# Pre-layernorm graph convolution with batch norm, leaky ReLU and residual add

A Trainium2 kernel in raw Bass, and a series of changes to it. Each change is traced through the code, then its result is given.

The kernel walks the 512 by 512 tiles of `adj` row group by row group, in an order that `make_schedule` fixes before any instruction is emitted. ACT and DVE sum each tile's rows for the degrees, Pool scales each `y` group by `dinv` at the diagonal use and splits it into `ysplit`, and PE transposes a tile, which ACT and DVE split into `hi` and `lo`, and multiplies it into one of two `acc` banks. Lower tiles are used when they arrive, a band of upper tiles waits in `keep`, the diagonal tile waits in `diag`, and the other upper tiles pass through `ring` again later. Each chain of products is closed over three stages: in the first ACT evacuates the bank, in the second PE folds the halves into `m0` and DVE adds them to `z` and scales finished rows, and in the third PE transposes finished rows into `m0`, DVE takes batch statistics and ACT copies them back to `z`. Explicit semaphores order the engines, and the tail applies the affine, leaky ReLU, transposes back and adds `x`.

## The reference

~~~python
import numpy as np
import jax
import jax.numpy as jnp
def _softmax(x, axis=-1):
    return jax.nn.softmax(x, axis=axis)
def _gelu(x):
    return jax.nn.gelu(x, approximate=True)
def _silu(x):
    return jax.nn.silu(x)
def _sigmoid(x):
    return jax.nn.sigmoid(x)
def _layernorm(x, axis=-1, eps=1e-05):
    m = jnp.mean(x, axis=axis, keepdims=True)
    v = jnp.var(x, axis=axis, keepdims=True)
    return (x - m) / jnp.sqrt(v + eps)
def _scatter_add(tgt, idx, src, axis=0):
    return tgt.at[idx].add(src)
def _segment_sum(src, seg, n):
    return jax.ops.segment_sum(src, seg, n)
kernel_name = 'mk_adj_preln_d1_adj_r2_1d6a3f'
def setup_inputs(seed: int=0):
    np.random.seed(seed)
    _w = jnp.asarray
    def _rec_inputs():
        import jax
        import jax.numpy as jnp
        _gk = jax.random.key(seed)
        x = 0.0002141 + 1 * jax.random.normal(jax.random.fold_in(_gk, 1), (8192, 64), jnp.float32)
        _a = jax.random.bernoulli(jax.random.fold_in(_gk, 2), 0.000976562, (8192, 8192))
        _a = jnp.logical_or(_a, jnp.eye(8192, dtype=bool))
        _af = _a.astype(jnp.float32)
        _af = _af * jax.random.uniform(jax.random.fold_in(_gk, 3), (8192, 8192), jnp.float32, 0.05, 1)
        adj = _af
        return (x, adj)
    x, adj = _rec_inputs()
    def _L0_gnn_setup():
        import jax, jax.numpy as jnp
        import numpy as np
        N = 6144
        D_IN = 64
        D_OUT = 64
        BN_EPS = 1e-05
        LEAKY_SLOPE = 0.01
        def _normalize_adj(A):
            n = A.shape[0]
            idx = jnp.arange(n)
            A = A.at[idx, idx].add(1.0)
            d = jax.lax.rsqrt(A.sum(axis=1))
            return d[:, None] * A * d[None, :]
        key = jax.random.key(seed)
        k_h, k_w, k_b, k_a = jax.random.split(key, 4)
        H = jax.random.normal(k_h, (N, D_IN), dtype=jnp.float32)
        W = jax.random.normal(k_w, (D_IN, D_OUT), dtype=jnp.float32) * (1.0 / np.sqrt(D_IN))
        b = jax.random.normal(k_b, (D_OUT,), dtype=jnp.float32) * 0.01
        gamma = jnp.ones((D_OUT,), dtype=jnp.float32)
        beta = jnp.zeros((D_OUT,), dtype=jnp.float32)
        A = jax.random.uniform(k_a, (N, N), dtype=jnp.float32)
        return {'H': H, 'W': W, 'b': b, 'gamma': gamma, 'beta': beta, 'A': A}
    _L0_gnn_all = _L0_gnn_setup()
    _L0_gnn_in = {k: v for k, v in _L0_gnn_all.items() if k in ('W', 'b', 'gamma', 'beta')}
    del _L0_gnn_all
    return {'x': x, 'adj': adj, 'L0_gnn_W': _L0_gnn_in['W'], 'L0_gnn_b': _L0_gnn_in['b'], 'L0_gnn_gamma': _L0_gnn_in['gamma'], 'L0_gnn_beta': _L0_gnn_in['beta']}
def reference(x, adj, L0_gnn_W, L0_gnn_b, L0_gnn_gamma, L0_gnn_beta):
    import jax
    import jax.numpy as jnp
    def _L0_gnn_ref(H, W, b, gamma, beta, A):
        import jax, jax.numpy as jnp
        import numpy as np
        N = 6144
        D_IN = 64
        D_OUT = 64
        BN_EPS = 1e-05
        LEAKY_SLOPE = 0.01
        def _normalize_adj(A):
            n = A.shape[0]
            idx = jnp.arange(n)
            A = A.at[idx, idx].add(1.0)
            d = jax.lax.rsqrt(A.sum(axis=1))
            return d[:, None] * A * d[None, :]
        A_hat = _normalize_adj(A)
        X = H @ W + b
        out = A_hat @ X
        mean = out.mean(axis=0)
        var = out.var(axis=0)
        out = (out - mean) * jax.lax.rsqrt(var + BN_EPS) * gamma + beta
        return jax.nn.leaky_relu(out, negative_slope=LEAKY_SLOPE)
    h = jnp.maximum(_layernorm(x, axis=-1), 0.0)
    x = x + _L0_gnn_ref(h, L0_gnn_W, L0_gnn_b, L0_gnn_gamma, L0_gnn_beta, adj)
    return x
_drawn_inputs = setup_inputs
def setup_inputs(seed=0):
    import zlib
    import numpy as np
    out = dict(_drawn_inputs(seed))
    spreads = {'L0_gnn_gamma': (1.0, 0.2), 'L0_gnn_beta': (0.0, 0.1)}
    factors = {'L0_gnn_b': 22.399}
    for name, (base, spread) in spreads.items():
        noise = np.random.default_rng([zlib.crc32(name.encode()), seed]).standard_normal(out[name].shape)
        drawn = base * np.exp(spread * noise) if base else spread * noise
        out[name] = jnp.asarray(drawn.astype(out[name].dtype))
    for name, factor in factors.items():
        out[name] = (out[name] * factor).astype(out[name].dtype)
    return out
~~~

## The kernel

This version passes the check below.

~~~python
from contextlib import ExitStack
import concourse.bass as bass
from concourse import mybir
P = 128
N = 8192
F = 64
TS = 512
G = N // TS
RB = TS // P
RING = 5
DEPTH = 5
LAG = DEPTH - 1
BAND = 3
N_KEEP = (BAND + 1) * BAND
EARLY = {8: (0, 1), 9: (2, 3)}
EARLY_TO = 8
LAST_ROWS = (0, 12, 1, 13, 2, 14, 3, 4, 5, 6, 7, 8, 9, 10, 11)
START = 2
NEAR = 3
CH = 8
CB = N // P // CH
LN_EPS = 1e-5
BN_EPS = 1e-5
SLOPE = 0.01
def make_schedule():
    steps, uses, loads, chains = [], [], [], []
    count = dict(ring=0, v=0, a=0)
    arrived = {}
    kept = {}
    busy = dict(v=0.0, a=0.0)
    def load(g, c, again=False):
        if c == g:
            place = ("diag", 0)
        elif not again and 0 < c - g <= BAND:
            place = ("keep", (g % (BAND + 1)) * BAND + c - g - 1)
        else:
            place = ("ring", count["ring"] % RING)
            count["ring"] += 1
        arrived[place] = arrived.get(place, 0) + 1
        loads.append(dict(g=g, c=c, place=place, nth=arrived[place], sum=None, use=None))
        if place[0] != "ring":
            kept[(g, c)] = loads[-1]
        return loads[-1]
    def new_chain(acc):
        chains.append(dict(acc=acc, uses=[]))
        return chains[-1]
    def add_use(ld, chain):
        u = dict(g=ld["g"], c=ld["c"], chain=chain, load=ld, m=len(uses))
        uses.append(u)
        chain["uses"].append(u)
        ld["use"] = u
        busy["v"] += 2.4
        busy["a"] += 1.9
        return u
    def summed(ld):
        for e in busy:
            busy[e] *= 0.9
        by = "v" if ld["c"] == ld["g"] or busy["v"] + 2.2 <= busy["a"] + 2.45 else "a"
        busy[by] += 2.2 if by == "v" else 2.45
        count[by] += 1
        ld["sum"] = (by, count[by])
    row_chain = {}
    for g in range(G):
        row_chain[g] = new_chain(g % 2)
        lower, upper = list(range(g)), list(range(g + 1 + BAND, G)) + list(range(g + 1, min(g + 1 + BAND, G)))
        order = []
        while lower or upper:
            if len(lower) * (G - 1 - g) >= len(upper) * g and lower:
                order.append(lower.pop(0))
            else:
                order.append(upper.pop(0))
        extra = []
        if g >= 1:
            extra.append((g - 1, g - 1, False, row_chain[g - 1]))
        if g >= BAND + 1:
            chain = new_chain((g - 1) % 2)
            r = g - 1 - BAND
            extra += [(r, c, False, chain) for c in range(r + 1, r + 1 + BAND)]
        for r in EARLY.get(g, ()):
            chain = new_chain((g - 1) % 2)
            extra += [(r, c, True, chain) for c in range(r + 1 + BAND, EARLY_TO)]
        gap = max(1, (G - 1 - START - NEAR) // (len(extra) + 1))
        since = 0
        def do_extra():
            r, c, again, chain = extra.pop(0)
            ld = load(r, c, True) if again else kept[(r, c)]
            steps.append(dict(kind="use", g=r, c=c, load=ld, use=add_use(ld, chain)))
        for at, c in enumerate(order):
            started = at >= START
            if extra and (started and since % gap == 0 or c == g - 1 and extra[0][0:2] == (g - 1, g - 1)):
                do_extra()
            since += started
            while 0 < c - g <= BAND and any(r == g - 1 - BAND for r, *_ in extra):
                do_extra()
            ld = load(g, c)
            u = None
            if c < g:
                u = add_use(ld, row_chain[g])
            summed(ld)
            steps.append(dict(kind="tile", g=g, c=c, load=ld, use=u))
        while extra:
            do_extra()
        ld = load(g, g)
        summed(ld)
        steps.append(dict(kind="diag", g=g, c=g, load=ld, use=None, sums_a=count["a"]))
    for step, then in zip(steps, steps[1:] + [None]):
        own = [step["load"]] if step["kind"] == "tile" else []
        step["sums"] = step.get("sums", []) + own
        if own and step["use"] is None and then and then["use"]:
            step["sums"], then["sums"] = [], step["sums"]
    acc = 0
    for n, g in enumerate(LAST_ROWS):
        chain = new_chain(acc)
        acc = 1 - acc
        start = (EARLY_TO if g < EARLY_TO - BAND - 1 else g + 1 + BAND) if g < G - 1 - BAND else g + 1
        for i, c in enumerate(range(start, G)):
            if n == 0 and i == 2:
                ld = kept[(G - 1, G - 1)]
                steps.append(dict(kind="use", g=G - 1, c=G - 1, load=ld, sums=[], use=add_use(ld, row_chain[G - 1])))
            ld = kept[(g, c)] if c - g <= BAND else load(g, c, True)
            steps.append(dict(kind="use", g=g, c=c, load=ld, sums=[], use=add_use(ld, chain)))
    chains.sort(key=lambda ch: ch["uses"][-1]["m"])
    rows = [ch["uses"][0]["g"] for ch in chains]
    finals = 0
    for k, ch in enumerate(chains):
        ch["k"], ch["g"] = k, rows[k]
        ch["opens"] = rows[k] not in rows[:k]
        ch["final"] = finals if rows[k] not in rows[k + 1:] else None
        finals += ch["final"] is not None
        begins = ch["uses"][0]["m"]
        before = [o["k"] for o in chains[:k] if o["acc"] == ch["acc"]]
        assert all(chains[o]["uses"][-1]["m"] < begins for o in before)
        ch["after"] = max(before, default=None)
    assert finals == G and len(uses) == G * G
    return steps, uses, loads, chains
def layer_kernel(nc, x, adj, w, b, gamma, beta, consts, out):
    fp32, fp32r = mybir.dt.float32, mybir.dt.float32r
    ACT, ALU, AX = mybir.ActivationFunctionType, mybir.AluOpType, mybir.AxisListType
    steps, uses, loads, chains = make_schedule()
    close_at = {}
    for ch in chains:
        for stage in range(1, 4):
            close_at.setdefault(ch["uses"][-1]["m"] + stage, []).append((stage, ch))
    n_uses = len(uses)
    adj_t = adj.rearrange("(g r p) (c k) -> g c p r k", p=P, r=RB, k=TS)
    x_t = x.rearrange("(n p) f -> p n f", p=P)
    out_t = out.rearrange("(n p) f -> p n f", p=P)
    NB = N // P
    with ExitStack() as ctx:
        def sb(name, shape, dt=fp32):
            return ctx.enter_context(nc.sbuf_tensor(name, shape, dt))
        def sem(name):
            return ctx.enter_context(nc.semaphore(name))
        ring = sb("ring", [P, RING, RB, TS])
        diag = sb("diag", [P, RB, TS])
        keep = sb("keep", [P, N_KEEP, RB, TS])
        y = sb("y", [P, NB, F])
        z = sb("z", [P, NB * F])
        hi = sb("hi", [P, DEPTH, TS], fp32r)
        lo = sb("lo", [P, DEPTH, TS], fp32r)
        ysplit = sb("ysplit", [P, 2, RB, 2 * F], fp32r)
        closed = sb("closed", [P, TS])
        cst = sb("cst", [P, 2 * P + F])
        ident, half, fold = cst[:, 0:P], cst[:, P:2 * P], cst[:, 2 * P:2 * P + F]
        w2 = sb("w2", [P, 2 * F])
        bias = sb("bias", [P, F])
        gam, bet = sb("gam", [P, 1]), sb("bet", [P, 1])
        junk = sb("junk", [P, 2, TS], mybir.dt.bfloat16)
        rowsum = sb("rowsum", [P, 2, RB, G])
        deg = sb("deg", [P, G, RB])
        dinv = sb("dinv", [P, G, RB])
        power = sb("power", [P, CB])
        mean, var, rstd = sb("mean", [P, CB]), sb("var", [P, CB]), sb("rstd", [P, CB])
        xc = keep[:, N_KEEP - 1, 0].rearrange("p (b f) -> p b f", f=F)
        sq = keep[:, N_KEEP - 1, 1].rearrange("p (b f) -> p b f", f=F)
        stats = sb("stats", [P, G, 6])
        mv = sb("mv", [P, 2])
        fin = sb("fin", [P, 8])
        tail_x = keep[:, 0:2].rearrange("p a r k -> p (a r k)")
        tail_o = keep[:, 2:4].rearrange("p a r k -> p (a r k)")
        h_t = keep[:, N_KEEP - 1, 2]
        tp = [ctx.enter_context(nc.psum_tensor(f"tp{j}", [P, TS], fp32)) for j in range(DEPTH)]
        acc = [ctx.enter_context(nc.psum_tensor(f"acc{j}", [P, TS], fp32)) for j in range(2)]
        m0 = ctx.enter_context(nc.psum_tensor("m0", [P, TS], fp32))
        def tile(place):
            kind, n = place
            return diag[:] if kind == "diag" else (ring if kind == "ring" else keep)[:, n]
        ring_in = [sem(f"ring_in{s}") for s in range(RING)]
        keep_in = [sem(f"keep_in{s}") for s in range(N_KEEP)]
        diag_in = sem("diag_in")
        x_in, small_in, const_in, w_in = sem("x_in"), sem("small_in"), sem("const_in"), sem("w_in")
        w_zero = sem("w_zero")
        sums_v, sums_a = sem("sums_v"), sem("sums_a")
        diag_ready = sem("diag_ready")
        tp_ready, hi_ready, lo_ready = sem("tp_ready"), sem("hi_ready"), sem("lo_ready")
        used = sem("used")
        y_hi, y_lo = sem("y_hi"), sem("y_lo")
        chain_done = sem("chain_done")
        evacuated, folded, combined = sem("evacuated"), sem("folded"), sem("combined")
        scaled, z_tp, z_stat, z_copied = sem("scaled"), sem("z_tp"), sem("z_stat"), sem("z_copied")
        deg_ready, dinv_ready, y_ready = sem("deg_ready"), sem("dinv_ready"), sem("y_ready")
        v_step, p_step = sem("v_step"), sem("p_step")
        power_set = sem("power_set")
        xc_ready, sq_ready, var_ready, rstd_ready = sem("xc_ready"), sem("sq_ready"), sem("var_ready"), sem("rstd_ready")
        h_ready, ht_tp, ht_ready, x_mm, x_ready = sem("h_ready"), sem("ht_tp"), sem("ht_ready"), sem("x_mm"), sem("x_ready")
        xl_in = sem("xl_in")
        mv_ready, mean_mm, q_ready, var_mm, bnv_ready, bnr_ready, ab_ready = (
            sem(n) for n in ("mv_ready", "mean_mm", "q_ready", "var_mm", "bnv_ready", "bnr_ready", "ab_ready"))
        affine, act_done, out_tp, out_ready, out_st = sem("affine"), sem("act_done"), sem("out_tp"), sem("out_ready"), sem("out_st")
        def wait_load(eng, ld):
            kind, n = ld["place"]
            eng.wait_ge(diag_in if kind == "diag" else (ring_in if kind == "ring" else keep_in)[n], 16 * ld["nth"])
        def in_turn(step, by, part_of_use, part_of_sum):
            parts = [(ld, r) for ld in step["sums"] if ld["sum"][0] == by for r in range(RB)]
            slots = RB if step["use"] else 1
            for j in range(slots):
                for ld, r in parts[len(parts) * j // slots:len(parts) * (j + 1) // slots]:
                    part_of_sum(ld, r)
                if step["use"]:
                    part_of_use(step["use"]["m"], j)
        def prologue(n, stage):
            n -= stage
            return n // 4 if 0 <= n < 4 * CH and n % 4 == 0 else None
        block = ctx.enter_context(nc.Block())
        @block.sync
        def _(sp):
            sp.dma_start(z[:], x_t).then_inc(x_in, 16)
            last = {}
            for ld in loads:
                before = last.get(ld["place"])
                if before is not None:
                    if before["sum"]:
                        by, nth = before["sum"]
                        sp.wait_ge(sums_v if by == "v" else sums_a, nth if by == "v" else RB * nth)
                    if before["use"]:
                        sp.wait_ge(tp_ready, RB * (before["use"]["m"] + 1))
                kind, n = ld["place"]
                s = diag_in if kind == "diag" else (ring_in if kind == "ring" else keep_in)[n]
                sp.dma_start(tile(ld["place"]), adj_t[ld["g"], ld["c"]]).then_inc(s, 16)
                last[ld["place"]] = ld
            sp.wait_ge(tp_ready, RB * (1 + max(u["m"] for u in uses if u["load"]["place"][0] == "keep")))
            sp.dma_start(tail_x, x_t).then_inc(xl_in, 16)
            for t in range(CH):
                sp.wait_ge(out_ready, t + 1)
                sp.dma_start(out_t[:, CB * t:CB * (t + 1), :],
                             tail_o[:, CB * F * t:CB * F * (t + 1)]).then_inc(out_st, 16)
            sp.wait_ge(out_st, 16 * CH)
        @block.gpsimd
        def _(pool):
            nc.gpsimd.memset(power[:], -0.5).then_inc(power_set, 1)
            pool.wait_ge(power_set, 1)
            seen_groups = [0]
            def scale_group(g):
                pool.wait_ge(deg_ready, g + 1)
                nc.gpsimd.tensor_tensor(dinv[:, g], deg[:, g], power[:, 0:RB], ALU.pow).then_inc(dinv_ready, 1)
                pool.wait_ge(dinv_ready, g + 1)
                pool.wait_ge(x_ready, g // 2 + 1)
                rows = y[:, RB * g:RB * (g + 1), :]
                nc.gpsimd.tensor_tensor(rows, rows, dinv[:, g].unsqueeze(2).to_broadcast([P, RB, F]),
                                        ALU.mult).then_inc(y_ready, 1)
                pool.wait_ge(y_ready, g + 1)
            for n, step in enumerate(steps):
                u = step["use"]
                if u is not None:
                    m, c = u["m"], u["c"]
                    if c == u["g"]:
                        scale_group(c)
                    if m >= 2:
                        pool.wait_ge(used, RB * (m - 1))
                    rows = y[:, RB * c:RB * (c + 1), :]
                    s = ysplit[:, m % 2]
                    nc.gpsimd.tensor_copy(s[:, :, 0:F], rows).then_inc(y_hi, 1)
                    pool.wait_ge(y_hi, m + 1)
                    nc.gpsimd.tensor_tensor(s[:, :, F:2 * F], rows, s[:, :, 0:F].bitcast(fp32),
                                            ALU.subtract).then_inc(y_lo, 1)
                t = prologue(n, 1)
                if t is not None:
                    pool.wait_ge(var_ready, t + 1)
                    nc.gpsimd.tensor_tensor(rstd[:], var[:], power[:], ALU.pow).then_inc(rstd_ready, 1)
            pool.wait_ge(bnv_ready, 1)
            nc.gpsimd.tensor_tensor(fin[:, 3:4], fin[:, 2:3], power[:, 0:1], ALU.pow).then_inc(bnr_ready, 1)
        @block.tensor
        def _(pe):
            def transposes(u, j):
                v = RB * u["m"] + j
                if j == 0:
                    if u["load"]["place"][0] == "diag":
                        pe.wait_ge(diag_ready, u["g"] + 1)
                    else:
                        wait_load(pe, u["load"])
                if v >= DEPTH:
                    pe.wait_ge(lo_ready, v - DEPTH + 1)
                for r in range(RB):
                    last = nc.tensor.transpose(tp[v % DEPTH][:, P * r:P * (r + 1)],
                                               tile(u["load"]["place"])[:, r, P * j:P * (j + 1)], ident)
                last.then_inc(tp_ready, 1)
            def products(u, j):
                m, ch = u["m"], u["chain"]
                first, last = u is ch["uses"][0], u is ch["uses"][-1]
                bank = acc[ch["acc"]][:]
                v = RB * m + j
                if j == 0:
                    pe.wait_ge(y_lo, m + 1)
                    if first and ch["after"] is not None:
                        pe.wait_ge(evacuated, ch["after"] + 1)
                pe.wait_ge(hi_ready, v + 1)
                nc.tensor.matmul(bank, ysplit[:, m % 2, j, :], hi[:, v % DEPTH, :],
                                 start=first and j == 0, stop=False)
                pe.wait_ge(lo_ready, v + 1)
                nc.tensor.matmul(bank, ysplit[:, m % 2, j, :], lo[:, v % DEPTH, :],
                                 start=False, stop=last and j == RB - 1).then_inc(used, 1)
            def close(stage, ch):
                k, g, f = ch["k"], ch["g"], ch["final"]
                if stage == 2:
                    pe.wait_ge(evacuated, k + 1)
                    if k >= 1:
                        pe.wait_ge(combined, k)
                        if before := [o["final"] for o in chains[:k] if o["final"] is not None]:
                            pe.wait_ge(z_copied, before[-1] + 1)
                    else:
                        pe.wait_ge(x_ready, CH)
                    for r in range(RB):
                        last = nc.tensor.matmul(m0[:, F * r:F * (r + 1)], closed[:, P * r:P * (r + 1)], fold,
                                                start=True, stop=True)
                    last.then_inc(folded, 1)
                if stage == 3 and f is not None:
                    pe.wait_ge(scaled, f + 1)
                    for r in range(2):
                        last = nc.tensor.transpose(m0[:, P * r:P * (r + 1)],
                                                   z[:, 2 * P * g + P * r:2 * P * g + P * (r + 1)], ident)
                    last.then_inc(z_tp, 1)
            pe.wait_ge(const_in, 16)
            u_done = 0
            for n, step in enumerate(steps):
                t = prologue(n, 3)
                if t is not None:
                    pe.wait_ge(h_ready, t + 1)
                    if t >= 1:
                        pe.wait_ge(x_ready, t)
                    for r in range(RB):
                        last = nc.tensor.transpose(m0[:, P * r:P * (r + 1)],
                                                   xc[:, 2 * r:2 * r + 2, :].rearrange("p b f -> p (b f)"), ident)
                    last.then_inc(ht_tp, 1)
                t = prologue(n, 4)
                if t is not None:
                    if t == 0:
                        pe.wait_ge(w_in, 32)
                    pe.wait_ge(ht_ready, t + 1)
                    for r in range(RB):
                        last = nc.tensor.matmul(m0[:, P * r:P * (r + 1)], h_t[:, P * r:P * (r + 1)], w2[:],
                                                start=True, stop=True)
                    last.then_inc(x_mm, 1)
                u = step["use"]
                if u is None:
                    continue
                for j in range(RB):
                    transposes(u, j)
                    v = RB * u["m"] + j - LAG
                    if v >= 0:
                        products(uses[v // RB], v % RB)
                for stage, ch in close_at.get(u["m"], ()):
                    close(stage, ch)
            for v in range(RB * n_uses - LAG, RB * n_uses):
                products(uses[v // RB], v % RB)
            for m in range(n_uses, n_uses + 3):
                for stage, ch in close_at.get(m, ()):
                    close(stage, ch)
            pe.wait_ge(mv_ready, 1)
            pe.wait_ge(z_copied, G)
            nc.tensor.matmul(m0[:, 0:1], half, mv[:, 0:1], start=True, stop=True).then_inc(mean_mm, 1)
            pe.wait_ge(q_ready, 1)
            nc.tensor.matmul(m0[:, 0:1], half, fin[:, 1:2], start=True, stop=True).then_inc(var_mm, 1)
            for t in range(CH):
                pe.wait_ge(act_done, t + 1)
                if t >= DEPTH:
                    pe.wait_ge(out_ready, t - DEPTH + 1)
                for r in range(RB):
                    at = CB * F * t + P * r
                    last = nc.tensor.transpose(tp[t % DEPTH][:, P * r:P * (r + 1)], z[:, at:at + P], ident)
                last.then_inc(out_tp, 1)
        @block.scalar
        def _(act):
            act.dma_start(cst[:], consts).then_inc(const_in, 16)
            act.wait_ge(w_zero, 1)
            act.dma_start(w2[0:F, 0:F], w).then_inc(w_in, 16)
            act.dma_start(w2[F:P, F:P], w).then_inc(w_in, 16)
            act.dma_start(bias[:], b.unsqueeze(0).to_broadcast([P, F])).then_inc(small_in, 16)
            for s, v in ((gam, gamma), (bet, beta)):
                for half_at in (0, F):
                    act.dma_start(s[half_at:half_at + F, :], v.unsqueeze(1)).then_inc(small_in, 16)
            def close(stage, ch):
                k, g, f = ch["k"], ch["g"], ch["final"]
                if stage == 1:
                    act.wait_ge(used, RB * (ch["uses"][-1]["m"] + 1))
                    if k >= 1:
                        act.wait_ge(folded, k)
                    nc.scalar.activation(closed[:], acc[ch["acc"]][:], ACT.Copy).then_inc(evacuated, 1)
                if stage == 3 and f is not None:
                    act.wait_ge(z_stat, f + 1)
                    nc.scalar.activation(z[:, 2 * P * g:2 * P * (g + 1)], m0[:, 0:2 * P],
                                         ACT.Copy).then_inc(z_copied, 1)
            def round_hi(m, j):
                v = RB * m + j
                act.wait_ge(tp_ready, v + 1)
                if v >= DEPTH:
                    act.wait_ge(used, v - DEPTH + 1)
                nc.scalar.activation(hi[:, v % DEPTH, :], tp[v % DEPTH][:], ACT.Copy).then_inc(hi_ready, 1)
            def sum_rows(ld, r):
                g, c, nth = ld["g"], ld["c"], ld["sum"][1]
                if r == 0:
                    wait_load(act, ld)
                    if g >= 2:
                        act.wait_ge(deg_ready, g - 1)
                done = RB * (nth - 1) + r
                if done >= 2:
                    act.wait_ge(sums_a, done - 1)
                nc.scalar.activation(junk[:, r % 2, :], tile(ld["place"])[:, r, :], ACT.Copy,
                                           accum_out=rowsum[:, g % 2, r, c:c + 1]).then_inc(sums_a, 1)
            for n, step in enumerate(steps):
                u = step["use"]
                in_turn(step, "a", round_hi, sum_rows)
                t = prologue(n, 0)
                if t is not None:
                    act.wait_ge(xc_ready, t + 1)
                    nc.scalar.activation(sq, xc, ACT.Square).then_inc(sq_ready, 1)
                t = prologue(n, 3)
                if t is not None:
                    act.wait_ge(ht_tp, t + 1)
                    if t >= 1:
                        act.wait_ge(x_mm, t)
                    nc.scalar.activation(h_t, m0[:], ACT.Copy).then_inc(ht_ready, 1)
                if u is not None:
                    for stage, ch in close_at.get(u["m"], ()):
                        close(stage, ch)
            for m in range(n_uses, n_uses + 3):
                for stage, ch in close_at.get(m, ()):
                    close(stage, ch)
            act.wait_ge(ab_ready, 1)
            for t in range(CH):
                part = z[:, CB * F * t:CB * F * (t + 1)]
                nc.scalar.activation(part, part, ACT.Identity, bias=fin[:, 6:7],
                                     scale=fin[:, 5:6]).then_inc(affine, 1)
        @block.vector
        def _(dve):
            nc.vector.memset(w2[:], 0.0).then_inc(w_zero, 1)
            own = [0]
            def link(ins):
                own[0] += 1
                ins.then_inc(v_step, 1)
                dve.wait_ge(v_step, own[0])
            def close(stage, ch):
                k, g, f = ch["k"], ch["g"], ch["final"]
                zg = z[:, 2 * P * g:2 * P * (g + 1)]
                if stage == 2:
                    dve.wait_ge(folded, k + 1)
                    rows = zg.rearrange("p (r f) -> p r f", f=F)
                    new = m0[:, 0:2 * P].rearrange("p (r f) -> p r f", f=F)
                    if ch["opens"]:
                        ins = nc.vector.tensor_copy(zg, m0[:, 0:2 * P])
                    else:
                        ins = nc.vector.tensor_tensor(rows, new, rows, ALU.add)
                    ins.then_inc(combined, 1)
                    if f is not None:
                        dve.wait_ge(combined, k + 1)
                        dve.wait_ge(dinv_ready, g + 1)
                        nc.vector.tensor_tensor(rows, rows, dinv[:, g].unsqueeze(2).to_broadcast([P, RB, F]),
                                                ALU.mult).then_inc(scaled, 1)
                if stage == 3 and f is not None:
                    dve.wait_ge(z_tp, f + 1)
                    nc.vector.bn_stats(stats[:, f, :], m0[:, 0:2 * P]).then_inc(z_stat, 1)
            def take_lo(m, j):
                v = RB * m + j
                dve.wait_ge(hi_ready, v + 1)
                if v >= DEPTH:
                    dve.wait_ge(used, v - DEPTH + 1)
                nc.vector.tensor_tensor(lo[:, v % DEPTH, :], tp[v % DEPTH][:], hi[:, v % DEPTH, :].bitcast(fp32),
                                        ALU.subtract).then_inc(lo_ready, 1)
            def sum_rows(ld, r):
                if r == 0:
                    wait_load(dve, ld)
                at = rowsum[:, ld["g"] % 2, r, ld["c"]:ld["c"] + 1]
                ins = nc.vector.tensor_reduce(at, tile(ld["place"])[:, r, :], AX.X, ALU.add)
                if r == RB - 1:
                    ins.then_inc(sums_v, 1)
            for n, step in enumerate(steps):
                u, g, c = step["use"], step["g"], step["c"]
                in_turn(step, "v", take_lo, sum_rows)
                if step["kind"] == "diag":
                    wait_load(dve, step["load"])
                    for r in range(RB):
                        at = diag[:, r, P * r:P * (r + 1)]
                        last = nc.vector.tensor_tensor(at, at, ident, ALU.add)
                    last.then_inc(diag_ready, 1)
                    dve.wait_ge(diag_ready, g + 1)
                    nc.vector.tensor_reduce(rowsum[:, g % 2, :, c:c + 1], diag[:], AX.X, ALU.add).then_inc(sums_v, 1)
                    dve.wait_ge(sums_v, step["load"]["sum"][1])
                    dve.wait_ge(sums_a, RB * step["sums_a"])
                    nc.vector.tensor_reduce(deg[:, g].unsqueeze(2), rowsum[:, g % 2], AX.X, ALU.add).then_inc(deg_ready, 1)
                t = prologue(n, 0)
                if t is not None:
                    xs = z[:, CB * F * t:CB * F * (t + 1)].rearrange("p (b f) -> p b f", f=F)
                    if t == 0:
                        dve.wait_ge(x_in, 16)
                        dve.wait_ge(const_in, 16)
                        dve.wait_ge(small_in, 80)
                    else:
                        dve.wait_ge(ht_tp, t)
                    link(nc.vector.tensor_reduce(mean[:].unsqueeze(2), xs, AX.X, ALU.add))
                    link(nc.vector.tensor_scalar(mean[:], mean[:], 1.0 / F, None, ALU.mult))
                    nc.vector.tensor_tensor(xc, xs, mean[:].unsqueeze(2).to_broadcast([P, CB, F]),
                                            ALU.subtract).then_inc(xc_ready, 1)
                t = prologue(n, 1)
                if t is not None:
                    dve.wait_ge(sq_ready, t + 1)
                    link(nc.vector.tensor_reduce(var[:].unsqueeze(2), sq, AX.X, ALU.add))
                    nc.vector.tensor_scalar(var[:], var[:], 1.0 / F, LN_EPS, ALU.mult, ALU.add).then_inc(var_ready, 1)
                t = prologue(n, 2)
                if t is not None:
                    dve.wait_ge(rstd_ready, t + 1)
                    link(nc.vector.tensor_scalar(xc, xc, 0.0, None, ALU.max))
                    nc.vector.tensor_tensor(xc, xc, rstd[:].unsqueeze(2).to_broadcast([P, CB, F]),
                                            ALU.mult).then_inc(h_ready, 1)
                t = prologue(n, 5)
                if t is not None:
                    dve.wait_ge(x_mm, t + 1)
                    nc.vector.tensor_tensor(y[:, CB * t:CB * (t + 1), :],
                                            m0[:].rearrange("p (b f) -> p b f", f=F),
                                            bias[:].unsqueeze(1).to_broadcast([P, CB, F]), ALU.add).then_inc(x_ready, 1)
                if u is not None:
                    for stage, ch in close_at.get(u["m"], ()):
                        close(stage, ch)
            for m in range(n_uses, n_uses + 3):
                for stage, ch in close_at.get(m, ()):
                    close(stage, ch)
            dve.wait_ge(z_stat, G)
            nc.vector.bn_aggr(mv[:], stats[:].rearrange("p g s -> p (g s)")).then_inc(mv_ready, 1)
            dve.wait_ge(mean_mm, 1)
            dve.wait_ge(mv_ready, 1)
            link(nc.vector.tensor_copy(fin[:, 4:5], m0[:, 0:1]))
            link(nc.vector.tensor_tensor(fin[:, 0:1], mv[:, 0:1], fin[:, 4:5], ALU.subtract))
            link(nc.vector.tensor_tensor(fin[:, 1:2], fin[:, 0:1], fin[:, 0:1], ALU.mult))
            nc.vector.tensor_tensor(fin[:, 1:2], fin[:, 1:2], mv[:, 1:2], ALU.add).then_inc(q_ready, 1)
            dve.wait_ge(var_mm, 1)
            nc.vector.tensor_scalar(fin[:, 2:3], m0[:, 0:1], BN_EPS, None, ALU.add).then_inc(bnv_ready, 1)
            dve.wait_ge(bnr_ready, 1)
            link(nc.vector.tensor_tensor(fin[:, 5:6], fin[:, 3:4], gam[:], ALU.mult))
            link(nc.vector.tensor_tensor(fin[:, 7:8], fin[:, 4:5], fin[:, 5:6], ALU.mult))
            nc.vector.tensor_tensor(fin[:, 6:7], bet[:], fin[:, 7:8], ALU.subtract).then_inc(ab_ready, 1)
            def leaky(t):
                dve.wait_ge(affine, t + 1)
                part = z[:, CB * F * t:CB * F * (t + 1)]
                nc.vector.scalar_tensor_tensor(part, part, SLOPE, part, ALU.mult, ALU.max).then_inc(act_done, 1)
            leaky(0)
            dve.wait_ge(xl_in, 16)
            for t in range(CH):
                if t + 1 < CH:
                    leaky(t + 1)
                dve.wait_ge(out_tp, t + 1)
                span = slice(CB * F * t, CB * F * (t + 1))
                nc.vector.tensor_tensor(tail_o[:, span], tp[t % DEPTH][:], tail_x[:, span],
                                        ALU.add).then_inc(out_ready, 1)
def kernel(x, adj, L0_gnn_W, L0_gnn_b, L0_gnn_gamma, L0_gnn_beta):
    import numpy as np
    import concourse.bacc as bacc
    from concourse.bass_utils import run_bass_kernel_spmd
    eye = np.eye(P, dtype=np.float32)
    same = np.tile(np.eye(F, dtype=np.float32), (2, 1))
    consts = np.concatenate([eye, 0.5 * np.tile(same, (1, 2)), same], axis=1)
    arrays = {"x": x, "adj": adj, "w": L0_gnn_W, "b": L0_gnn_b, "gamma": L0_gnn_gamma, "beta": L0_gnn_beta,
              "consts": consts}
    arrays = {f"{k}_dram": np.ascontiguousarray(v) for k, v in arrays.items()}
    nc = bacc.Bacc("TRN2", target_bir_lowering=False, num_devices=1)
    args = [nc.dram_tensor(k, v.shape, mybir.dt.from_np(v.dtype), kind="ExternalInput").ap()
            for k, v in arrays.items()]
    out = nc.dram_tensor("out_dram", (N, F), mybir.dt.float32, kind="ExternalOutput").ap()
    layer_kernel(nc, *args, out)
    return run_bass_kernel_spmd(nc, [arrays], core_ids=[0]).results[0]["out_dram"]
~~~

## The check

Each version is built for the chip and then run in the instruction-level simulator with its race detector on. The run must end, and the outputs must be finite and agree with the reference within bounds. A version can fail by a data race (a PSUM bank conflict among them), a semaphore race, a deadlock, NaN or inf, wrong values, a read of memory that it has not written, or a refusal by the build. The simulator fills memory that was never written with NaN and refuses most reads of bytes that still belong to an earlier tile.

## Change 1, to the kernel above

~~~diff
--- before.py
+++ after.py
@@ -12,11 +12,9 @@
 LAG = DEPTH - 1
 BAND = 3
 N_KEEP = (BAND + 1) * BAND
-EARLY = {8: (0, 1), 9: (2, 3)}
+EARLY = {5: (0,), 8: (1,), 9: (2, 3)}
 EARLY_TO = 8
 LAST_ROWS = (0, 12, 1, 13, 2, 14, 3, 4, 5, 6, 7, 8, 9, 10, 11)
-START = 2
-NEAR = 3
 CH = 8
 CB = N // P // CH
 LN_EPS = 1e-5
@@ -79,15 +77,16 @@
         for r in EARLY.get(g, ()):
             chain = new_chain((g - 1) % 2)
             extra += [(r, c, True, chain) for c in range(r + 1 + BAND, EARLY_TO)]
-        gap = max(1, (G - 1 - START - NEAR) // (len(extra) + 1))
-        since = 0
+        first = min(2, g - 1)
+        gap = max(1, (G - 1 - BAND - first) // (len(extra) + 1))
+        lowers = since = 0
         def do_extra():
             r, c, again, chain = extra.pop(0)
             ld = load(r, c, True) if again else kept[(r, c)]
             steps.append(dict(kind="use", g=r, c=c, load=ld, use=add_use(ld, chain)))
-        for at, c in enumerate(order):
-            started = at >= START
-            if extra and (started and since % gap == 0 or c == g - 1 and extra[0][0:2] == (g - 1, g - 1)):
+        for c in order:
+            started = lowers > first or (lowers == first and c < g)
+            if extra and started and (since % gap == 0 or c == g - 1 and extra[0][0:2] == (g - 1, g - 1)):
                 do_extra()
             since += started
             while 0 < c - g <= BAND and any(r == g - 1 - BAND for r, *_ in extra):
@@ -96,6 +95,7 @@
             u = None
             if c < g:
                 u = add_use(ld, row_chain[g])
+                lowers += 1
             summed(ld)
             steps.append(dict(kind="tile", g=g, c=c, load=ld, use=u))
         while extra:
~~~

The change moves the early reload of row 0 to `g == 5` in `EARLY`, drops `START` and `NEAR`, and starts the extra uses by a count of lower tiles. Two things are to be checked: whether each `y` group is scaled by `scale_group` before any use of `EARLY` splits it into `ysplit`, and whether the use of `(g - 1, g - 1)` precedes that of `(g, g - 1)`.

`scale_group(c)` is called under `if c == u["g"]`, so `y` group `c` is scaled at the use of `(c, c)`. For `c` below 15 that use stands in `extra` of row `c + 1`, because `deg` of row `c` is complete only at that row's diagonal step. With `5: (0,)`, row 5 gets uses of row 0 for `c in range(r + 1 + BAND, EARLY_TO)`, which is columns 4 to 7. Use (4, 4) heads `extra`, so group 4 is scaled. Groups 5, 6 and 7 are scaled in rows 6, 7 and 8.

Pool therefore copies three unscaled groups into `ysplit`, and PE adds tiles (0, 5), (0, 6) and (0, 7) times plain `X` to row group 0. `LAST_ROWS` starts row 0 at `EARLY_TO`, so these tiles are not used again.

At `c == g - 1`, `lowers` is `g - 1` and `first` is at most that, so `started` is true and the clause pops `(g - 1, g - 1)` if it still heads `extra`. That place holds. Output rows 0 to 511 lack three `dinv` factors and are wrong.

Verdict: it gives wrong values.

Result: the version gave wrong values.

~~~text
output 0 (8192, 64): relative error 8.570e-02 (under 2e-2 is asked for); farthest at (134, 24): 6.252283573150635 for 1.6316828727722168
~~~

## Change 2, to the kernel above

This one passes the check and is taken as given; some later changes start from it.

~~~diff
--- before.py
+++ after.py
@@ -79,8 +79,9 @@
         for r in EARLY.get(g, ()):
             chain = new_chain((g - 1) % 2)
             extra += [(r, c, True, chain) for c in range(r + 1 + BAND, EARLY_TO)]
-        gap = max(1, (G - 1 - START - NEAR) // (len(extra) + 1))
-        since = 0
+        first = min(2, g - 1)
+        gap = max(1, (G - 1 - BAND - first) // (len(extra) + 1))
+        lowers = since = 0
         def do_extra():
             r, c, again, chain = extra.pop(0)
             ld = load(r, c, True) if again else kept[(r, c)]
~~~

## Change 3, on top of change 2

~~~diff
--- before.py
+++ after.py
@@ -86,9 +86,9 @@
             r, c, again, chain = extra.pop(0)
             ld = load(r, c, True) if again else kept[(r, c)]
             steps.append(dict(kind="use", g=r, c=c, load=ld, use=add_use(ld, chain)))
-        for at, c in enumerate(order):
-            started = at >= START
-            if extra and (started and since % gap == 0 or c == g - 1 and extra[0][0:2] == (g - 1, g - 1)):
+        for c in order:
+            started = lowers > first or (lowers == first and c < g)
+            if extra and started and (since % gap == 0 or c == g - 1 and extra[0][0:2] == (g - 1, g - 1)):
                 do_extra()
             since += started
             while 0 < c - g <= BAND and any(r == g - 1 - BAND for r, *_ in extra):
@@ -97,6 +97,7 @@
             u = None
             if c < g:
                 u = add_use(ld, row_chain[g])
+                lowers += 1
             summed(ld)
             steps.append(dict(kind="tile", g=g, c=c, load=ld, use=u))
         while extra:
@@ -145,7 +146,7 @@
     n_uses = len(uses)
     adj_t = adj.rearrange("(g r p) (c k) -> g c p r k", p=P, r=RB, k=TS)
     x_t = x.rearrange("(n p) f -> p n f", p=P)
-    out_t = out.rearrange("(n p) f -> p n f", p=P)
+    tail_rows = [v.rearrange("(t g h q i) f -> g q t h (i f)", t=CH, g=2, h=2, i=RB) for v in (x, out)]
     NB = N // P
     with ExitStack() as ctx:
         def sb(name, shape, dt=fp32):
@@ -177,8 +178,8 @@
         stats = sb("stats", [P, G, 6])
         mv = sb("mv", [P, 2])
         fin = sb("fin", [P, 8])
-        tail_x = keep[:, 0:2].rearrange("p a r k -> p (a r k)")
-        tail_o = keep[:, 2:4].rearrange("p a r k -> p (a r k)")
+        tail_x = keep[:, 0:2].rearrange("p a r k -> p (a r k)").rearrange("p (t h k) -> p t h k", t=CH, h=2)
+        tail_o = keep[:, 2:4].rearrange("p a r k -> p (a r k)").rearrange("p (t h k) -> p t h k", t=CH, h=2)
         h_t = keep[:, N_KEEP - 1, 2]
         tp = [ctx.enter_context(nc.psum_tensor(f"tp{j}", [P, TS], fp32)) for j in range(DEPTH)]
         acc = [ctx.enter_context(nc.psum_tensor(f"acc{j}", [P, TS], fp32)) for j in range(2)]
@@ -240,12 +241,14 @@
                 sp.dma_start(tile(ld["place"]), adj_t[ld["g"], ld["c"]]).then_inc(s, 16)
                 last[ld["place"]] = ld
             sp.wait_ge(tp_ready, RB * (1 + max(u["m"] for u in uses if u["load"]["place"][0] == "keep")))
-            sp.dma_start(tail_x, x_t).then_inc(xl_in, 16)
+            for g in range(2):
+                for h in range(2):
+                    sp.dma_start(tail_x[F * g:F * (g + 1), :, h], tail_rows[0][g][:, :, h]).then_inc(xl_in, 16)
             for t in range(CH):
                 sp.wait_ge(out_ready, t + 1)
-                sp.dma_start(out_t[:, CB * t:CB * (t + 1), :],
-                             tail_o[:, CB * F * t:CB * F * (t + 1)]).then_inc(out_st, 16)
-            sp.wait_ge(out_st, 16 * CH)
+                for g in range(2):
+                    sp.dma_start(tail_rows[1][g][:, t], tail_o[F * g:F * (g + 1), t]).then_inc(out_st, 16)
+            sp.wait_ge(out_st, 16 * 2 * CH)
         @block.gpsimd
         def _(pool):
             nc.gpsimd.memset(power[:], -0.5).then_inc(power_set, 1)
@@ -320,8 +323,8 @@
                             pe.wait_ge(z_copied, before[-1] + 1)
                     else:
                         pe.wait_ge(x_ready, CH)
-                    for r in range(RB):
-                        last = nc.tensor.matmul(m0[:, F * r:F * (r + 1)], closed[:, P * r:P * (r + 1)], fold,
+                    for at, r in enumerate((0, 2, 1, 3)):
+                        last = nc.tensor.matmul(m0[:, F * at:F * (at + 1)], closed[:, P * r:P * (r + 1)], fold,
                                                 start=True, stop=True)
                     last.then_inc(folded, 1)
                 if stage == 3 and f is not None:
@@ -376,8 +379,8 @@
                 if t >= DEPTH:
                     pe.wait_ge(out_ready, t - DEPTH + 1)
                 for r in range(RB):
-                    at = CB * F * t + P * r
-                    last = nc.tensor.transpose(tp[t % DEPTH][:, P * r:P * (r + 1)], z[:, at:at + P], ident)
+                    every_fourth = z[:, CB * F * t:CB * F * (t + 1)].rearrange("p (m i) -> p i m", i=RB)[:, r]
+                    last = nc.tensor.transpose(tp[t % DEPTH][:, P * r:P * (r + 1)], every_fourth, ident)
                 last.then_inc(out_tp, 1)
         @block.scalar
         def _(act):
@@ -464,7 +467,9 @@
                     if f is not None:
                         dve.wait_ge(combined, k + 1)
                         dve.wait_ge(dinv_ready, g + 1)
-                        nc.vector.tensor_tensor(rows, rows, dinv[:, g].unsqueeze(2).to_broadcast([P, RB, F]),
+                        pairs = zg.rearrange("p (r h f) -> p r h f", h=2, f=F)
+                        d = dinv[:, g].rearrange("p (h r) -> p r h", h=2)
+                        nc.vector.tensor_tensor(pairs, pairs, d.unsqueeze(3).to_broadcast([P, 2, 2, F]),
                                                 ALU.mult).then_inc(scaled, 1)
                 if stage == 3 and f is not None:
                     dve.wait_ge(z_tp, f + 1)
@@ -552,13 +557,15 @@
                 part = z[:, CB * F * t:CB * F * (t + 1)]
                 nc.vector.scalar_tensor_tensor(part, part, SLOPE, part, ALU.mult, ALU.max).then_inc(act_done, 1)
             leaky(0)
-            dve.wait_ge(xl_in, 16)
+            dve.wait_ge(xl_in, 64)
             for t in range(CH):
                 if t + 1 < CH:
                     leaky(t + 1)
                 dve.wait_ge(out_tp, t + 1)
-                span = slice(CB * F * t, CB * F * (t + 1))
-                nc.vector.tensor_tensor(tail_o[:, span], tp[t % DEPTH][:], tail_x[:, span],
+                rows, x_rows, o_rows = tp[t % DEPTH][:], tail_x[:, t], tail_o[:, t]
+                nc.vector.tensor_tensor(o_rows.rearrange("p h (i f) -> p h i f", f=F),
+                                        rows.rearrange("p (i h f) -> p h i f", h=2, f=F),
+                                        x_rows.rearrange("p h (i f) -> p h i f", f=F),
                                         ALU.add).then_inc(out_ready, 1)
 def kernel(x, adj, L0_gnn_W, L0_gnn_b, L0_gnn_gamma, L0_gnn_beta):
     import numpy as np
~~~

The change starts the extra uses by counting lower tiles, and reorders row blocks from the `fold` products to the output so that tail DMAs move four-row runs. Two things are to be checked: whether `scale_group(g - 1)` precedes the use of tile `c == g - 1`, and whether `dinv`, `every_fourth` and `tail_rows` assign the same row to each element of `z`.

Lower tiles come in ascending order, so at `c == g - 1` the count `lowers` is `g - 1`, and `first` is at most `g - 1`. Either `lowers > first`, or they are equal with `c < g`; `started` is true. `(g - 1, g - 1)` heads `extra`, so it is popped there unless it has gone already. Pool walks `steps` in order and `scale_group` ends with a wait on `y_ready`, so tile `(g, g - 1)` meets scaled rows.

The `fold` products put row blocks 0, 2, 1, 3 into column blocks 0 to 3. Block `2r + h` of `pairs` meets `dinv` column `2h + r`: 0, 2, 1, 3. After stage 3, column `128r + p` in partition half `h` holds row `512g + 256h + 128r + p`.

In part `t`, `every_fourth` number `i` moves column `256g' + 4q + i` to partition `64g' + q`, which is row `1024t + 512g' + 256h + 4q + i`, the split `(t g h q i)`. The add reads `tp` as `(i h f)`. Four loads raise `xl_in` to 64, and sixteen stores raise `out_st` to 256, as waited.

Verdict: it passes the check.

Result: the version passed the check.

## Change 4, on top of change 2

~~~diff
--- before.py
+++ after.py
@@ -79,16 +79,16 @@
         for r in EARLY.get(g, ()):
             chain = new_chain((g - 1) % 2)
             extra += [(r, c, True, chain) for c in range(r + 1 + BAND, EARLY_TO)]
-        first = min(2, g - 1)
+        first = min(3, g - 1)
         gap = max(1, (G - 1 - BAND - first) // (len(extra) + 1))
         lowers = since = 0
         def do_extra():
             r, c, again, chain = extra.pop(0)
             ld = load(r, c, True) if again else kept[(r, c)]
             steps.append(dict(kind="use", g=r, c=c, load=ld, use=add_use(ld, chain)))
-        for at, c in enumerate(order):
-            started = at >= START
-            if extra and (started and since % gap == 0 or c == g - 1 and extra[0][0:2] == (g - 1, g - 1)):
+        for c in order:
+            started = lowers > first or (lowers == first and c < g)
+            if extra and started and (since % gap == 0 or c == g - 1 and extra[0][0:2] == (g - 1, g - 1)):
                 do_extra()
             since += started
             while 0 < c - g <= BAND and any(r == g - 1 - BAND for r, *_ in extra):
~~~

The change sets `first` to `min(3, g - 1)` and replaces the `START` test in the tile loop by one on `lowers` and `first`, which now also gates the `c == g - 1` clause. Two things are to be checked: whether `started` becomes true in time in every `g` with extra uses, and whether `scale_group(g - 1)` runs before the use of `(g, g - 1)` reads that `y` group.

`lowers = since = 0` is the one assignment of `lowers`, so `started` reads `0 > first or (0 == first and c < g)`. `first` is 0 in row 1, 1 in row 2, 2 in row 3 and 3 afterwards. Among the rows with extra uses, `started` is therefore true only in row 1, at tile 0. In every later row the `c == g - 1` clause is shut too, and extras leave the list only in the `while 0 < c - g <= BAND` drain or in `while extra` behind the tiles.

In row 3, `extra` is `[(2, 2)]`. The drain looks for row `g - 1 - BAND`, which is -1, and pops nothing. Tiles (3, 0), (3, 1) and (3, 2) become uses inside the loop, and (2, 2) is appended after it. Pool follows that order: it splits `y` group 2 for (3, 2), and only at (2, 2) does `scale_group(2)` multiply that group by `dinv`.

Row group 3 thus adds tile (3, 2) times unscaled `X`. Row 2 does so with (2, 1), and row 15, which has no upper tile to drain at, with (15, 14). The values are wrong.

Verdict: it gives wrong values.

Result: the version gave wrong values.

~~~text
output 0 (8192, 64): relative error 7.601e-02 (under 2e-2 is asked for); farthest at (1746, 55): 6.3544602394104 for 2.1859447956085205
~~~

## Change 5, on top of change 2

~~~diff
--- before.py
+++ after.py
@@ -79,7 +79,7 @@
         for r in EARLY.get(g, ()):
             chain = new_chain((g - 1) % 2)
             extra += [(r, c, True, chain) for c in range(r + 1 + BAND, EARLY_TO)]
-        first = min(2, g - 1)
+        first = min(5, g - 1)
         gap = max(1, (G - 1 - BAND - first) // (len(extra) + 1))
         lowers = since = 0
         def do_extra():
~~~

The change raises the cap in `first` from 2 to 5, which alters the `gap` between extra uses while the loop still starts them by `START`. Two things are to be checked: whether each extra use follows the scaling of the `y` group it reads, and whether chains sharing an `acc` bank stay disjoint in order, with `evacuated` reached before the next chain's first product.

`extra` begins with `(g - 1, g - 1)`, then the three kept tiles of row `g - 1 - BAND`, whose columns end at `g - 1`, then in rows 8 and 9 the `EARLY` tiles, whose columns end at 7. `do_extra` pops from the front, so `scale_group(g - 1)` precedes every other extra. Four extras give `gap` 1 where `10 // 5` gave 2; this moves later pops nearer to the first, never ahead of it. Tile `(g, g - 1)` is covered by the `c == g - 1` clause, which is not joined to `started`; row 1 needs it at position 0.

Extra chains take bank `(g - 1) % 2` and `row_chain[g]` takes `g % 2`. Within a row the extras follow list order, and `while extra` empties the list before row `g + 1` opens its chain.

For a chain ending at use `m`, PE finishes its products during use `m + 1`. ACT's stage 1 follows `round_hi` of `m + 1`, waiting for `used` at `4(m + 1)` and for a fold PE places no later than use `m + 1`. The next chain's first product is issued at use `m + 2` or later, behind `evacuated`.

Verdict: it passes the check.

Result: the version passed the check.

## Change 6, on top of change 3

~~~diff
--- before.py
+++ after.py
@@ -15,8 +15,6 @@
 EARLY = {8: (0, 1), 9: (2, 3)}
 EARLY_TO = 8
 LAST_ROWS = (0, 12, 1, 13, 2, 14, 3, 4, 5, 6, 7, 8, 9, 10, 11)
-START = 2
-NEAR = 3
 CH = 8
 CB = N // P // CH
 LN_EPS = 1e-5
@@ -323,15 +321,15 @@
                             pe.wait_ge(z_copied, before[-1] + 1)
                     else:
                         pe.wait_ge(x_ready, CH)
-                    for at, r in enumerate((0, 2, 1, 3)):
-                        last = nc.tensor.matmul(m0[:, F * at:F * (at + 1)], closed[:, P * r:P * (r + 1)], fold,
+                    for r in range(RB):
+                        last = nc.tensor.matmul(m0[:, F * r:F * (r + 1)], closed[:, P * r:P * (r + 1)], fold,
                                                 start=True, stop=True)
                     last.then_inc(folded, 1)
                 if stage == 3 and f is not None:
                     pe.wait_ge(scaled, f + 1)
+                    blocks = z[:, 2 * P * g:2 * P * (g + 1)].rearrange("p (h r f) -> p r h f", h=2, f=F)
                     for r in range(2):
-                        last = nc.tensor.transpose(m0[:, P * r:P * (r + 1)],
-                                                   z[:, 2 * P * g + P * r:2 * P * g + P * (r + 1)], ident)
+                        last = nc.tensor.transpose(m0[:, P * r:P * (r + 1)], blocks[:, r], ident)
                     last.then_inc(z_tp, 1)
             pe.wait_ge(const_in, 16)
             u_done = 0
@@ -467,9 +465,7 @@
                     if f is not None:
                         dve.wait_ge(combined, k + 1)
                         dve.wait_ge(dinv_ready, g + 1)
-                        pairs = zg.rearrange("p (r h f) -> p r h f", h=2, f=F)
-                        d = dinv[:, g].rearrange("p (h r) -> p r h", h=2)
-                        nc.vector.tensor_tensor(pairs, pairs, d.unsqueeze(3).to_broadcast([P, 2, 2, F]),
+                        nc.vector.tensor_tensor(rows, rows, dinv[:, g].unsqueeze(2).to_broadcast([P, RB, F]),
                                                 ALU.mult).then_inc(scaled, 1)
                 if stage == 3 and f is not None:
                     dve.wait_ge(z_tp, f + 1)
~~~

The change restores block order in the `fold` products and the plain `dinv` multiply, moves the block reordering into the stage 3 transposes through `blocks`, and deletes `START` and `NEAR`. Two things are to be checked: whether `nc.tensor.transpose` accepts the strided `blocks[:, r]` and orders its columns as `(h f)`, and whether the columns of `z` then match the rows named by `every_fourth` and `tail_rows`.

`blocks` views 256 columns of `z` as `(h r f)` with sizes 2, 2 and 64. `blocks[:, r]` keeps two free dimensions: `h` with step 128 and count 2, and `f` with step 1 and count 64. A run of 64 elements ends where the other `r` begins, so no single step covers all 128 columns and the two do not merge. The Trainium skill, "TensorE: Matmul & The Clock Gate", defines a transpose as a matmul, `out = in.T @ identity`. The data is thus the stationary operand, which takes the partitions and one column step. `every_fourth` fits that, with step 4 and count 128; `blocks[:, r]` does not, and the build refuses it where `close` emits stage 3.

The rows themselves would agree. `fold` and `dinv` both keep block order, and column set `(h f)` of `blocks[:, r]` holds row blocks `r` and `2 + r`. That is row `512g + 256h + 128r + p`, which `every_fourth` and `tail_rows` expect. `START` and `NEAR` are unread in the version it starts from. The stage 3 operand alone stops the build.

Verdict: the build refuses it.

Result: the version was refused by the build.

~~~text
AssertionError: matmul: the stationary operand (lhsT) lowers to [[4096, 128], [128, 2], [1, 64]], which must be a [K, M] pattern with exactly one free dimension (got 3 dims including the partition dim); slice or rearrange lhsT so its free dims merge (the compiler back end: "RHS AP can only have one free dimension")
  line 580, in kernel: layer_kernel(nc, *args, out)
  line 284, in layer_kernel: @block.tensor
  line 364, in _: close(stage, ch)
  line 332, in close: last = nc.tensor.transpose(m0[:, P * r:P * (r + 1)], blocks[:, r], ident)
~~~

## Change 7, on top of change 5

~~~diff
--- before.py
+++ after.py
@@ -15,8 +15,6 @@
 EARLY = {8: (0, 1), 9: (2, 3)}
 EARLY_TO = 8
 LAST_ROWS = (0, 12, 1, 13, 2, 14, 3, 4, 5, 6, 7, 8, 9, 10, 11)
-START = 2
-NEAR = 3
 CH = 8
 CB = N // P // CH
 LN_EPS = 1e-5
@@ -79,16 +77,16 @@
         for r in EARLY.get(g, ()):
             chain = new_chain((g - 1) % 2)
             extra += [(r, c, True, chain) for c in range(r + 1 + BAND, EARLY_TO)]
-        first = min(5, g - 1)
+        first = min(3, g - 1)
         gap = max(1, (G - 1 - BAND - first) // (len(extra) + 1))
         lowers = since = 0
         def do_extra():
             r, c, again, chain = extra.pop(0)
             ld = load(r, c, True) if again else kept[(r, c)]
             steps.append(dict(kind="use", g=r, c=c, load=ld, use=add_use(ld, chain)))
-        for at, c in enumerate(order):
-            started = at >= START
-            if extra and (started and since % gap == 0 or c == g - 1 and extra[0][0:2] == (g - 1, g - 1)):
+        for c in order:
+            started = lowers > first or (lowers == first and c < g)
+            if extra and started and (since % gap == 0 or c == g - 1 and extra[0][0:2] == (g - 1, g - 1)):
                 do_extra()
             since += started
             while 0 < c - g <= BAND and any(r == g - 1 - BAND for r, *_ in extra):
@@ -97,6 +95,7 @@
             u = None
             if c < g:
                 u = add_use(ld, row_chain[g])
+                lowers += 1
             summed(ld)
             steps.append(dict(kind="tile", g=g, c=c, load=ld, use=u))
         while extra:
~~~

The change sets the cap in `first` to 3, starts the extra uses by a count of lower tiles that the loop now advances, and deletes `START` and `NEAR`. Two things are to be checked: whether the use of `(g - 1, g - 1)` precedes that of `(g, g - 1)` for every `g`, and whether all uses of row `g - 1 - BAND` precede the reload of their `keep` slots.

`lowers` rises in the `if c < g` branch, and lower tiles come in ascending order, so ahead of tile `c < g` it equals `c`. `started` first becomes true at tile `first`, with `since` at 0, so an extra, if any is left, is popped there whatever `gap` is. `first` is `min(3, g - 1)`, never past `g - 1`, and the head of `extra` is `(g - 1, g - 1)`. Its use therefore precedes that of `(g, g - 1)`, unless the drain popped it sooner still, and `scale_group(g - 1)` runs first on Pool.

Slot `(g % 4) * 3 + c - g - 1` was last owned by row `g - 4`, which is `g - 1 - BAND`. The `while 0 < c - g <= BAND` loop stands ahead of `load(g, c)` and pops until no extra of that row is left.

Row 4 runs 0, 8, 9, 10, 1, 11, 12, 13, 2, 14, 15, 5, 3, 6, 7. At tile 5 `started` is false, yet the drain pops (3, 3), (0, 1), (0, 2) and (0, 3) before slot 0 is loaded. The DMA queue then waits for `tp_ready` at `RB * (m + 1)`, so PE has read the old tile.

Verdict: it passes the check.

Result: the version passed the check.

## Change 8, to the kernel above

~~~diff
--- before.py
+++ after.py
@@ -463,7 +463,9 @@
                     if f is not None:
                         dve.wait_ge(combined, k + 1)
                         dve.wait_ge(dinv_ready, g + 1)
-                        nc.vector.tensor_tensor(rows, rows, dinv[:, g].unsqueeze(2).to_broadcast([P, RB, F]),
+                        pairs = zg.rearrange("p (r h f) -> p r h f", h=2, f=F)
+                        d = dinv[:, g].rearrange("p (h r) -> p r h", h=2)
+                        nc.vector.tensor_tensor(pairs, pairs, d.unsqueeze(3).to_broadcast([P, 2, 2, F]),
                                                 ALU.mult).then_inc(scaled, 1)
                 if stage == 3 and f is not None:
                     dve.wait_ge(z_tp, f + 1)
~~~

The change multiplies the closed rows in `z` by `dinv` through four-dimensional views, `pairs` and `d`, in place of `rows` and a plain broadcast. Two things are to be checked: whether each block of `pairs` meets the `dinv` column of the row block that the `fold` products put there, and whether `d.unsqueeze(3).to_broadcast([P, 2, 2, F])` is a legal operand for `tensor_tensor`.

The `fold` loop writes `closed[:, P * r:P * (r + 1)]` into `m0[:, F * r:F * (r + 1)]`, and `zg` takes `m0[:, 0:2 * P]` in that order, so column block `b` of `zg` holds row block `b`. `dinv[:, g]` has column `b` for the same row block. `pairs` splits the blocks as `(r h)`, so block `b` is `2r + h`. `d` splits the columns as `(h r)`, so the entry at `(r, h)` is column `2h + r`. Blocks 0, 1, 2, 3 therefore meet columns 0, 2, 1, 3.

Blocks 1 and 2 are multiplied by each other's `dinv`. In each group of 512 rows, offsets 128 to 383 get the factor of a row 128 away, whose degree is a different sum of random entries. `bn_stats` then takes statistics over those values too.

The operand is legal. `d.unsqueeze(3)` has steps 1, 2 and 0 over counts 2, 2 and 64, three free dimensions as in `pairs`, and the plain broadcast already used a zero step. The instruction runs, with the wrong factors.

Verdict: it gives wrong values.

Result: the version gave wrong values.

~~~text
output 0 (8192, 64): relative error 1.932e-01 (under 2e-2 is asked for); farthest at (7371, 53): 3.9640653133392334 for 9.733139991760254
~~~

## Change 9, to the kernel above

~~~diff
--- before.py
+++ after.py
@@ -375,8 +375,8 @@
                 if t >= DEPTH:
                     pe.wait_ge(out_ready, t - DEPTH + 1)
                 for r in range(RB):
-                    at = CB * F * t + P * r
-                    last = nc.tensor.transpose(tp[t % DEPTH][:, P * r:P * (r + 1)], z[:, at:at + P], ident)
+                    every_fourth = z[:, CB * F * t:CB * F * (t + 1)].rearrange("p (m i) -> p i m", i=RB)[:, r]
+                    last = nc.tensor.transpose(tp[t % DEPTH][:, P * r:P * (r + 1)], every_fourth, ident)
                 last.then_inc(out_tp, 1)
         @block.scalar
         def _(act):
~~~

The change makes the final transposes read every fourth column of each `z` part instead of 128 adjacent columns. Two things are to be checked: whether each partition of `tp[t % DEPTH]` holds the row that `tail_x` and `out_t` place on that partition, and whether the strided view `every_fourth` is a legal operand for `nc.tensor.transpose`.

After stage 3, column `128s + p` of part `t` of `z`, in partition half `h`, holds row `1024t + 256s + 128h + p`, with `s` from 0 to 3. `tail_x` and `out_t` use `(n p) f -> p n f`, so partition `m`, columns `128r + 64h` onward of a part, belong to row `1024t + 256r + 128h + m`. Adjacent columns `128r + m` would bring that row to that place.

`every_fourth` number `r` brings column `4m + r` to partition `m` instead. For `r` 0 and `m` 1 that is column 4, so row `1024t + 4` of the result is added to `x` of row `1024t + 1` and stored there. The two column numbers agree only when `3m = 127r`, at `m` 0 with `r` 0 and at `m` 127 with `r` 3. At every other pair of `m` and `r` the partition holds a foreign row.

As an operand the view is legal: partitions and one free dimension with step 4 and count 128, reaching column 511 of the 512. The build and all semaphores are unaffected, and the output rows come out permuted against `x`.

Verdict: it gives wrong values.

Result: the version gave wrong values.

~~~text
output 0 (8192, 64): relative error 6.885e-01 (under 2e-2 is asked for); farthest at (8082, 53): 8.492302894592285 for -1.2084648609161377
~~~

## Change 10, on top of change 3

~~~diff
--- before.py
+++ after.py
@@ -15,8 +15,6 @@
 EARLY = {8: (0, 1), 9: (2, 3)}
 EARLY_TO = 8
 LAST_ROWS = (0, 12, 1, 13, 2, 14, 3, 4, 5, 6, 7, 8, 9, 10, 11)
-START = 2
-NEAR = 3
 CH = 8
 CB = N // P // CH
 LN_EPS = 1e-5
@@ -323,15 +321,15 @@
                             pe.wait_ge(z_copied, before[-1] + 1)
                     else:
                         pe.wait_ge(x_ready, CH)
-                    for at, r in enumerate((0, 2, 1, 3)):
-                        last = nc.tensor.matmul(m0[:, F * at:F * (at + 1)], closed[:, P * r:P * (r + 1)], fold,
+                    for r in range(RB):
+                        last = nc.tensor.matmul(m0[:, F * r:F * (r + 1)], closed[:, P * r:P * (r + 1)], fold,
                                                 start=True, stop=True)
                     last.then_inc(folded, 1)
                 if stage == 3 and f is not None:
                     pe.wait_ge(scaled, f + 1)
+                    blocks = z[:, 2 * P * g:2 * P * (g + 1)].rearrange("p (h r f) -> p r h f", h=2, f=F)
                     for r in range(2):
-                        last = nc.tensor.transpose(m0[:, P * r:P * (r + 1)],
-                                                   z[:, 2 * P * g + P * r:2 * P * g + P * (r + 1)], ident)
+                        last = nc.tensor.transpose(m0[:, P * r:P * (r + 1)], blocks[:, r], ident)
                     last.then_inc(z_tp, 1)
             pe.wait_ge(const_in, 16)
             u_done = 0
~~~

The change restores block order in the `fold` products, moves the reordering into the stage 3 transposes through `blocks`, and deletes `START` and `NEAR`. Two things are to be checked: whether `nc.tensor.transpose` accepts the strided `blocks[:, r]` and orders its columns as `(h f)`, and whether the multiply through `pairs` and `d` gives each row block of `z` its own `dinv` column.

`rearrange("p (h r f) -> p r h f", h=2, f=F)` gives `blocks[:, r]` two free dimensions: `h`, count 2, step 128, and `f`, count 64, step 1. Between the two runs of 64 lies the block of the other `r`, so they do not join into one step over 128 columns. By the Trainium skill, "TensorE: Matmul & The Clock Gate", a transpose is the matmul `out = in.T @ identity`, with the data as stationary operand. That operand is a matrix of partitions by columns under one column step, and `blocks[:, r]` is not. The intended column order `(h f)` is right, yet the build refuses the call in stage 3 of PE's `close`.

The multiply holds a second fault. `fold` now leaves row block `b` at column block `b` of `z`. The version it starts from reads `dinv` through `d` as `(h r)` against `pairs` as `(r h)`, so blocks 0, 1, 2, 3 meet columns 0, 2, 1, 3, and blocks 1 and 2 would take each other's factor. That would show only in computed values, and the build stops before any are computed.

Verdict: the build refuses it.

Result: the version was refused by the build.

~~~text
AssertionError: matmul: the stationary operand (lhsT) lowers to [[4096, 128], [128, 2], [1, 64]], which must be a [K, M] pattern with exactly one free dimension (got 3 dims including the partition dim); slice or rearrange lhsT so its free dims merge (the compiler back end: "RHS AP can only have one free dimension")
  line 582, in kernel: layer_kernel(nc, *args, out)
  line 284, in layer_kernel: @block.tensor
  line 364, in _: close(stage, ch)
  line 332, in close: last = nc.tensor.transpose(m0[:, P * r:P * (r + 1)], blocks[:, r], ident)
~~~
